# A change to a kernel

A Trainium2 kernel in raw Bass. Each change is traced through the code before it is run; then its result is given, and at the end why.

## The inputs

From the reference program:

~~~python
kernel_name = 'mk_prb_d1_jaxref_r8_d39e0a'
_drawn_inputs = setup_inputs
def setup_inputs(seed: int=0):
    np.random.seed(seed)
    _w = jnp.asarray
    def _L0_attn_setup():
        import jax, jax.numpy as jnp
        import numpy as np
        NUM_BUCKETS = 63
        def _rp_bucket(N):
            rel = jnp.arange(N)[None, :] - jnp.arange(N)[:, None]
            half = NUM_BUCKETS // 2
            return (jnp.clip(rel, -half, half) + half).astype(jnp.int32)
        key = jax.random.key(seed)
        ks = jax.random.split(key, 7)
        B, N, C, H = (4, 128, 128, 16)
        hd = C // H
        g = lambda k, shp, sc: jax.random.normal(k, shp, jnp.float32) * sc
        return {'x': g(ks[0], (B, N, C), 1.0), 'w_qkv': g(ks[1], (3 * C, C), C ** (-0.5)), 'w_proj': g(ks[2], (C, C), C ** (-0.5)), 'b_proj': jnp.zeros((C,), jnp.float32), 'rpe_q_table': g(ks[3], (H, hd, NUM_BUCKETS), 0.02), 'rpe_k_table': g(ks[4], (H, hd, NUM_BUCKETS), 0.02), 'rpe_v_table': g(ks[5], (H, NUM_BUCKETS, hd), 0.02)}
    _L0_attn_in = _L0_attn_setup()
    def _L0_ffn_setup():
        import jax, jax.numpy as jnp
        import numpy as np
        E = 64
        K = 6
        CAP = 64
        ROUTE_SCALE = 1.0
        key = jax.random.key(seed)
        ks = jax.random.split(key, 9)
        B, S, D, I = (2, 128, 128, 88)
        SI = 2 * I
        s = 0.02
        return {'x': jax.random.normal(ks[0], (B, S, D), jnp.float32), 'gate_w': jax.random.normal(ks[1], (E, D), jnp.float32) * s, 'gate_b': jnp.zeros((E,), jnp.float32), 'w1': jax.random.normal(ks[2], (E, I, D), jnp.float32) * s, 'w2': jax.random.normal(ks[3], (E, D, I), jnp.float32) * s, 'w3': jax.random.normal(ks[4], (E, I, D), jnp.float32) * s, 'ws1': jax.random.normal(ks[5], (SI, D), jnp.float32) * s, 'ws2': jax.random.normal(ks[6], (D, SI), jnp.float32) * s, 'ws3': jax.random.normal(ks[7], (SI, D), jnp.float32) * s}
    _L0_ffn_in = _L0_ffn_setup()
    _d = {'L0_attn_x': _L0_attn_in['x'], 'L0_attn_w_qkv': _L0_attn_in['w_qkv'], 'L0_attn_w_proj': _L0_attn_in['w_proj'], 'L0_attn_b_proj': _L0_attn_in['b_proj'], 'L0_attn_rpe_q_table': _L0_attn_in['rpe_q_table'], 'L0_attn_rpe_k_table': _L0_attn_in['rpe_k_table'], 'L0_attn_rpe_v_table': _L0_attn_in['rpe_v_table'], 'L0_ffn_gate_w': _L0_ffn_in['gate_w'], 'L0_ffn_gate_b': _L0_ffn_in['gate_b'], 'L0_ffn_w1': _L0_ffn_in['w1'], 'L0_ffn_w2': _L0_ffn_in['w2'], 'L0_ffn_w3': _L0_ffn_in['w3'], 'L0_ffn_ws1': _L0_ffn_in['ws1'], 'L0_ffn_ws2': _L0_ffn_in['ws2'], 'L0_ffn_ws3': _L0_ffn_in['ws3']}
    _x0 = _d['L0_attn_x']
    _d['L0_attn_x'] = jax.random.normal(jax.random.fold_in(jax.random.key(seed), 1), (4, 1024, 128), dtype=_x0.dtype)
    del _x0
    return _d
def setup_inputs(seed=0):
    import zlib
    import numpy as np
    out = dict(_drawn_inputs(seed))
    spreads = {'L0_attn_b_proj': (0.0, 0.367), 'L0_ffn_gate_b': (0.0, 0.8)}
    factors = {'L0_attn_rpe_q_table': 39.96,
     'L0_attn_rpe_k_table': 64.0,
     'L0_attn_rpe_v_table': 16.493,
     'L0_ffn_gate_w': 8.0,
     'L0_ffn_w1': 8.0,
     'L0_ffn_w2': 8.0,
     'L0_ffn_w3': 8.0,
     'L0_ffn_ws1': 8.0,
     'L0_ffn_ws2': 8.0,
     'L0_ffn_ws3': 8.0}
    for name, (base, spread) in spreads.items():
        noise = np.random.default_rng([zlib.crc32(name.encode()), seed]).standard_normal(out[name].shape)
        drawn = base * np.exp(spread * noise) if base else spread * noise
        out[name] = jnp.asarray(drawn.astype(out[name].dtype))
    for name, factor in factors.items():
        out[name] = (out[name] * factor).astype(out[name].dtype)
    return out
~~~

## The kernel

This version passes the check below. Parts that the changes do not touch are left out, as marked.

~~~python
import concourse.bass as bass
from concourse import mybir
from contextlib import ExitStack
class Sig:
    def __init__(self, sem):
        self.sem = sem
        self.n = 0
class Line:
    def __init__(self):
        self.q = []
        self.seen = {}
    def do(self, f, sig=None, by=1):
# ... lines 13 to 16 left out
        self.q.append(lambda e: f(e).then_inc(sig.sem, by))
        return sig, sig.n
    def dma(self, sig, out, in_):
        return self.do(lambda e: e.dma_start(out, in_), sig, 16)
    def wait(self, sig, n=None):
        n = sig.n if n is None else n
        if n and n > self.seen.get(id(sig), 0):
            self.seen[id(sig)] = n
            self.q.append(lambda e: e.wait_ge(sig.sem, n))
    def after(self, *tokens):
        for t in tokens:
            if t is not None:
                self.wait(*t)
# ... lines 30 to 35 left out
    def carve(self, cols, dt=mybir.dt.float32):
        n = (cols + 1) // 2 if dt is mybir.dt.bfloat16 else cols
        n = (n + 7) // 8 * 8
        v = self.arena[:, self.at:self.at + n]
        self.at += n
        assert self.at <= self.end, (self.at, self.end)
        return (v if dt is mybir.dt.float32 else v.bitcast(dt))[:, 0:cols]
# ... lines 43 to 47 left out
def fused_block(nc, x, w_qkvT, w_qk, w_projT, b_proj, rk, rq, rv, rvL, rvR, gate_wT, gate_b,
# ... lines 49 to 55 left out
    T, NB, H, B = 4096, 32, 16, 4
# ... lines 57 to 61 left out
    EPS = 1e-5
    NEG = -3.0e38
# ... lines 64 to 72 left out
    Vd = scratch("Vd", [H, 128, NB * 8], fp32)
# ... lines 74 to 79 left out
    TX = T + 64
    XNd = scratch("XNd", [TX, 128], fp32)
    Wd = scratch("Wd", [TX * 64, 1], fp32)
# ... lines 83 to 85 left out
    with ctx:
        def sig(name):
            return Sig(ctx.enter_context(nc.semaphore(name)))
        arena = ctx.enter_context(nc.sbuf_tensor("arena", [128, 51 * 1024], fp32))
        psum = ctx.enter_context(nc.psum_tensor("psum", [128, 4096], fp32))
        bank = lambda i: psum[:, 512 * i:512 * i + 512]
        psB, psA = psum[:, 0:1024], [bank(2), bank(3), bank(4)]
        PE, ACTL, DVE, POOL, SP = Line(), Line(), Line(), Line(), Line()
# ... lines 94 to 97 left out
        pool = lambda f: POOL.do(f, oPOOL)
        ev = {}
        whole = Area(arena, 0, 51 * 1024)
        carve = whole.carve
        ident = carve(128)
        wproj = carve(128)
        Sidx = carve(NB * 8, i32).rearrange("p (n k) -> p n k", k=8)
        tokid = carve(NB, i32)
        identb = carve(128, bf16)
        tvl = carve(256).rearrange("p (a n) -> p a n", a=2)
        mx = [carve(48).rearrange("p (n c) -> p n c", c=6) for _ in range(2)]
# ... lines 109 to 112 left out
        dump = [carve(192) for _ in range(2)]
        PVs = [carve(256) for _ in range(2)]
        Vs = carve(NB * 8)
        TK = [carve(3 * 128, bf16).rearrange("p (a n) -> p a n", a=3) for _ in range(2)]
# ... lines 117 to 120 left out
        KLR = [aKLR.carve(2048, bf16).rearrange("p (a n) -> p a n", a=2) for _ in range(3)]
        QS = [aKLR.carve(T, bf16), None]
        K0 = [aKLR.carve(T + 64, bf16), None]
        NSL = 24
# ... lines 125 to 131 stand in the diff
        WB = [aWB.carve(32 * 192).rearrange("p (n c) -> p n c", c=192), None]
        aR1 = whole.area(2048 + 2080)
        QS[1] = aR1.carve(T, bf16)
        K0[1] = aR1.carve(T + 64, bf16)
        aR2 = whole.area(32 * 192)
# ... lines 137 to 143 stand in the diff
        XB = aR3.carve(256)
        W13 = [aR3.carve(704) for _ in range(2)]
        W2 = [aR3.carve(512).rearrange("p (e n) -> p e n", e=4) for _ in range(2)]
        EX = aR3.carve(256)
        HG = aR3.carve(256)
        GG = aR3.carve(256)
        YO = [aR3.carve(512).rearrange("p (e n) -> p e n", e=4) for _ in range(2)]
        Tg = aR3.carve(32, i32)
        Ts = aR3.carve(64, i32)
        Wi = aR3.carve(64, i32)
        ie = aR3.carve(64, i32)
        Wt = aR3.carve(64)
        def again(a, cols):
            start = a.end - cols
            return Area(arena, start, cols)
# ... lines 159 to 165 stand in the diff
        gb = r2.carve(64)
        bp = r2.carve(128)
        n3 = aR3.end - (aR2.end)
        r3 = again(aR3, n3)
        XN = r3.carve(T).rearrange("p (n c) -> p n c", c=128)
        stats = r3.carve(NB * 6).rearrange("p (n c) -> p n c", c=6)
        mv = r3.carve(NB * 2).rearrange("p (n c) -> p n c", c=2)
        rstd = r3.carve(NB)
        eps = r3.carve(1)
        wqkv = r3.carve(384)
        wnat = r3.carve(256).rearrange("p (a n) -> p a n", a=2)
        WF = r3.carve(1024).rearrange("p (a g n) -> p a g n", a=2, g=4)
# ... lines 178 to 180 left out
        tr = r3.carve(2 * 63).rearrange("p (a n) -> p a n", a=2)
        tp = r3.carve(6 * 63, bf16).rearrange("p (a n) -> p a n", a=6)
        tpad = r3.carve(6 * 127, bf16).rearrange("p (a n) -> p a n", a=6)
        VS = again(aDS, T).carve(T).rearrange("p (h n d) -> p h n d", h=H, d=8)
        PC = [Area(arena, aWB.end - 6144 + 3072 * i, 3072).carve(12 * 512, bf16)
              .rearrange("p (t a n) -> p t a n", t=4, a=3) for i in range(2)]
        Rs = again(aP, 3072).carve(4 * 512).rearrange("p (a n) -> p a n", a=4)
        rvs = Area(arena, aP.end - 1024, 1024).carve(63 * 8)
        r0 = again(aWB, 6144)
        T0s = r0.carve(255 * 8)
# ... lines 191 to 197 stand in the diff
        Cp = q3.carve(2048, bf16).rearrange("p (n c) -> p n c", c=64)
        Z = SB.rearrange("p n c -> p (n c)")[:, 0:2048].rearrange("p (n c) -> p n c", c=64)
        KP = RB.rearrange("p n c -> p (n c)")[:, 0:2048].rearrange("p (n c) -> p n c", c=64)
        M8 = q3.carve(256).rearrange("p (n c) -> p n c", c=8)
        Z8 = q3.carve(256).rearrange("p (n c) -> p n c", c=8)
        bad = q3.carve(256).rearrange("p (n c) -> p n c", c=8)
        gm = q3.carve(NB)
        gs = q3.carve(NB)
        e1 = q3.carve(64, i32)
        e1f = q3.carve(64)
        trib = q3.carve(128, bf16)
        oneb = q3.carve(128, bf16)
        trif = q3.carve(128)
        zrow = q3.carve(128)
        sinit = q3.carve(128, i32)
        dX = [sig(f"dma_x{i}") for i in range(8)]
        dIn = [sig(f"dma_in{i}") for i in range(3)]
# ... lines 215 to 252 stand in the diff
            for i in range(4):
                n = 4 * c + i
                t = pe(lambda e, n=n, i=i: e.matmul(bank(5)[:, 128 * i:128 * i + 128], XT[:, 128 * n:128 * n + 128],
                                                    wqkv[:, 256:384], start=True, stop=True, skip_group_check=True))
            ev["pv", c] = t
        def values_out(c):
# ... lines 259 to 278 stand in the diff
            SP.dma(dC, QS[b][72:108, :].rearrange("p (r n) -> p r n", r=4), four(cst[0], 72, 108))
            for lo, hi in ((48, 72), (96, 111)):
                SP.dma(dC, K0[b][lo:hi, 32:32 + T].rearrange("p (r n) -> p r n", r=4), four(cst[1], lo, hi))
            ev["const", b] = SP.dma(dC, TK[b][48:96, :, 0:127],
                                    cst[4, 48:96, 384:768].rearrange("p (a n) -> p a n", a=3)[:, :, 0:127])
        def operand_edges(b):
            POOL.after(ev.get("xtused") if b else None)
            pool(lambda e: e.memset(K0[b][:, 0:32], 0.0))
            ev["edge", b] = pool(lambda e: e.memset(K0[b][:, 32 + T:64 + T], 0.0))
        spare = [(bank(5 + i), sig(f"spare{i}_taken")) for i in range(3)]
        order = [0, 1, 2]
        def next_spare(keep=False):
            i = order.pop(0)
# ... lines 292 to 294 left out
            PE.wait(free)
            return (i, o, free) if keep else (o, free)
        def spares_taken():
            return [(g, g.n) for _, g in spare]
# ... lines 299 to 311 left out
        def rows_of(d, h, first, reps, step, c):
            return bass.AP(tensor=d.tensor, offset=(8 * h * 3 + first) * T + c.start,
                           ap=[[step * T, reps], [3 * T, 8], [1, c.stop - c.start]])
        def load_head(h, b0, b1):
            b = h % 2
            SP.after(ev.get(("B", 32 * (h - 2) + 8 * b1 - 1)), ev.get(("A", 32 * (h - 2) + 8 * b1 - 1)))
            c = slice(1024 * b0, 1024 * b1)
            k = slice(32 + c.start, 32 + c.stop)
# ... lines 320 to 326 stand in the diff
            for r, first, reps in ((0, 0, 3), (3, 0, 2), (5, 0, 1)):
                SP.dma(dK0[b], K0[b][8 * r:8 * r + 8 * reps, k], rows_of(KPd, h, first, reps, 1, c))
            ev["head", h] = SP.dma(dK0[b], K0[b][72:96, k], KFd[8 * h:8 * h + 8, :, c].rearrange("r a n -> (r a) n"))
            ev["headQ", h] = dQS[b], dQS[b].n
        def load_values(h):
            b = h % 2
            SP.after(ev.get(("VB", h - 1)))
            t = SP.dma(dVs, Vs, Vd[h])
            DVE.after(t, ev.get(("PV", 32 * (h - 1) - 1)), ev["ones", b])
            for a in range(2):
                ev["VB", h] = dve(lambda e, a=a: e.tensor_tensor(
                    VB[b][:, a, :, 0:8], Vs.rearrange("p (n d) -> p n d", d=8),
                    tvl[:, a, 8 * h:8 * h + 8].unsqueeze(1).to_broadcast([128, NB, 8]), ALU.add))
        def load_tables(h):
            b = h % 2
            SP.after(ev.get(("OTAB", h - 2)))
            for t, lo, n, w in ((T0d, 0, 128, 255), (TLd, 128, 32, 159), (TRd, 160, 32, 159)):
                src = bass.AP(tensor=t.tensor, offset=h * w * 8, ap=[[8, 128], [1, 8 * n]])
                ev["TT", h] = SP.dma(dTT[b], TT[b][:, lo:lo + n, :].rearrange("p u d -> p (u d)"), src)
        def load_klr(u):
            h, b = divmod(u, 4)
            s, k0 = u % 3, K0[h % 2]
            SP.after(ev.get(("B", 8 * (u - 2) - 1)), ev.get(("A", 8 * (u - 2) - 1)), ev["head", h])
            c = slice(32 + 1024 * b, 32 + 1024 * b + 1024)
            SP.dma(dKLR[s], KLR[s][0:48, :, :], k0[0:48, c].unsqueeze(1).to_broadcast([48, 2, 1024]))
            for a in range(2):
                ev["KLR", u] = SP.dma(dKLR[s], KLR[s][96:108, a, :], k0[72 + 12 * a:84 + 12 * a, c])
        def load_dw(u):
            h, b = divmod(u, 4)
            s = u % 3
            SP.after(ev.get(("B", 8 * (u - 2) - 1)), ev.get(("Af", 16 * (u - 2) - 1)), ev["DWo", h], ev["zero", s])
            for g in range(4):
                v = DWb[32 * g:32 * g + 32, 8 * s * 288:(8 * s + 8) * 288].rearrange("p (n c) -> p n c", c=288)
                src = DWd[h].rearrange("(b n g) (s c) -> b g s n c", b=4, n=8, s=32)[b, g]
                ev["DW", u] = SP.dma(dDW[s], v[:, :, 96 + 32 * g:192 + 32 * g], src)
        def dw_expand(h):
            DVE.after((dTQ, dTQ.n), ev.get(("DWq", h - 1)))
            p = TQ[0:48, 0:96].ap
            src = bass.AP(tensor=TQ.tensor, offset=TQ.offset, ap=[list(p[0])[:1] + [48], [1, 32], [1, 96]])
            ev["TQx", h] = dve(lambda e: e.tensor_copy(TQx[0:48, :, :], src))
        def dw_q(h, s0, ns):
            b = h % 2
            PE.after(ev["head", h], ev["headQ", h], ev["TQx", h], ev["const", b])
# ... lines 370 to 378 left out
        def dw_k(h, k):
            b = h % 2
            PE.wait(dTK[b])
# ... lines 382 to 400 left out
        def otab(h, c):
# ... lines 402 to 407 left out
            for kk in range(2):
                k = 2 * c + kk
                for part in range(2):
                    if part == 1 and not (k < 2 or k > 5):
                        continue
                    for tau in range(4):
# ... lines 414 to 430 left out
                        st = first[tau]
# ... lines 432 to 573 left out
        def dispatch():
# ... lines 575 to 581 left out
            POOL.wait(dSc)
# ... lines 583 to 585 left out
            POOL.wait(dTb)
# ... lines 587 to 631 left out
                def f(c=c):
                    DVE.after(x3)
                    t = dve(lambda e: e.reciprocal(EX[0:88, 64 * c:64 * c + 64], EX[0:88, 64 * c:64 * c + 64]))
                    if c == 3:
                        DVE.after(t, gg, ev.get(("E3", q - 1)))
                        ev["HG", q] = dve(lambda e: e.tensor_tensor(HG[0:88, :], GG[0:88, :], EX[0:88, :], ALU.mult))
                dve_later.append(f)
        def moe3(q):
# ... lines 640 to 649 left out
            for i in range(4):
                POOL.wait(dYa)
                ev["Y", q] = POOL.do(lambda e, i=i: e.indirect_dma_start(
                    out=Yd, out_offset=ix(ap=Ts[0:64, 4 * q + i:4 * q + i + 1], axis=0), in_=YO[q % 2][0:64, i, :],
                    in_offset=None, bounds_check=TX - 1, oob_is_err=True, compute_op=ALU.add), dYa, 16)
        def shared(c, a):
            xs = slice(512 * c, 512 * c + 512)
            PE.after(ev["xt", c], (dIn[2], dIn[2].n))
            o, free = next_spare()
            t = pe(lambda e: e.matmul(o[0:88, :], ws13[:, 88 * a:88 * a + 88], XT[:, xs], start=True, stop=True))
            ACTL.after(t, ev.get(("z", c - 2)))
            s = ACTL.do(lambda e: e.activation(HT[c % 2][0:88, a, :], o[0:88, :], ACT.Silu), free)
            o2, free2 = next_spare()
            t = pe(lambda e: e.matmul(o2[0:88, :], ws13[:, 176 + 88 * a:264 + 88 * a], XT[:, xs], start=True, stop=True))
            ev["xtused"] = t
            DVE.after(s, t)
            ev["ht", c, a] = DVE.do(lambda e: e.tensor_tensor(HT[c % 2][0:88, a, :], o2[0:88, :], HT[c % 2][0:88, a, :], ALU.mult), free2)
        def shared_out(c):
            PE.after(ev["ht", c, 0], ev["ht", c, 1])
            o, free = next_spare()
            for i in range(4):
                for a in range(2):
                    t = pe(lambda e, i=i, a=a: e.matmul(o[:, 128 * i:128 * i + 128], HT[c % 2][0:88, a, 128 * i:128 * i + 128],
# ... lines 673 to 675 left out
            ev["y", c] = DVE.do(lambda e: e.tensor_tensor(
                X[:, 4 * c:4 * c + 4, :], o.rearrange("p (n c) -> p n c", c=128), X[:, 4 * c:4 * c + 4, :], ALU.add), free)
        def gate(i):
            PE.after(ev["xt", 2 * i + 1], (dIn[2], dIn[2].n))
            o, free = next_spare()
            for k in range(8):
# ... lines 682 to 728 stand in the diff
            r = slice(8 * g, 8 * g + 8)
            pe(lambda e: e.matmul(o, trib, Mk[:, r, :].rearrange("p n c -> p (n c)"), start=True, stop=False))
            t = pe(lambda e: e.matmul(o, oneb, Cp[:, r, :].rearrange("p n c -> p (n c)"), start=False, stop=True))
            b3 = o.rearrange("p (n c) -> p n c", c=64)
            DVE.after(t, ev["chain"])
# ... lines 734 to 743 stand in the diff
                    chain(lambda e: e.tensor_scalar(bad[:, :, :], Z8[:, :, :], 0.0, 1.0e6, op0=ALU.is_equal, op1=ALU.mult))
                    chain(lambda e: e.scalar_tensor_tensor(out=Sidx[:, :, :], in0=Z8[:, :, :], scalar=-1.0, in1=bad[:, :, :],
                                                           op0=ALU.add, op1=ALU.add))
                    ev["routed"] = ev["chain"]
            dve_later.append(later)
        xv = x.rearrange("(n p) c -> p n c", p=128)
        SP.dma(dX[0], X[:, 0:4, :], xv[:, 0:4, :])
        for k, o, i in ((0, mk, cmask), (0, tab[:, 0, :], rk), (0, tab[:, 1, :], rq),
                        (0, wnat[:, :, :], w_qk.rearrange("(a p) c -> p a c", p=128)), (0, wqkv, w_qkvT)):
            SP.dma(dIn[k], o, i)
        for i in range(1, 8):
            SP.dma(dX[i], X[:, 4 * i:4 * i + 4, :], xv[:, 4 * i:4 * i + 4, :])
        for k, o, i in ((1, rvs[0:16, :], rv),
                        (2, wg, gate_wT), (2, gb, gate_b.to_broadcast([128, 64])),
                        (2, bp, b_proj.to_broadcast([128, 128])),
                        (2, ws13[:, 0:176], ws1T), (2, ws13[:, 176:352], ws3T),
                        (2, ws2[0:88, 0, :], ws2T[0:88, :]), (2, ws2[0:88, 1, :], ws2T[88:176, :]),
                        (2, tvl[:, 0, :], rvL.to_broadcast([128, 128])), (2, tvl[:, 1, :], rvR.to_broadcast([128, 128])),
                        (2, wproj, w_projT)):
            SP.dma(dIn[k], o, i)
        SP.dma(dC, TQx[48:72, :, :], cst[4, 48:72, 0:96].unsqueeze(1).to_broadcast([24, 32, 96]))
# ... lines 765 to 768 left out
        POOL.after(pool(lambda e: e.memset(ident, 0.0)))
        tIdent = pool(lambda e: e.affine_select(out=ident, in_=ident, pattern=[[-1, 128]],
                                                compare_op=ALU.not_equal, fill=1.0, base=0, channel_multiplier=1))
        for i in range(4):
# ... lines 773 to 779 stand in the diff
        ev["identb"] = dve(lambda e: e.tensor_copy(identb, ident))
        tEps = dve(lambda e: e.memset(eps, EPS))
        POOL.wait(dIn[0])
        tq = pool(lambda e: e.tensor_scalar(tab[:, 1, :], tab[:, 1, :], SCALE, 0.0, op0=ALU.mult, op1=ALU.add))
        ev["tab"] = tq
        POOL.after(tq)
        POOL.after(pool(lambda e: e.tensor_copy(tp[:, 0:2, :], tab[:, :, :])))
        POOL.after(pool(lambda e: e.tensor_tensor(tr[:, :, :], tab[:, :, :], tp[:, 0:2, :], ALU.subtract)))
        POOL.after(pool(lambda e: e.tensor_copy(tp[:, 2:4, :], tr[:, :, :])))
        POOL.after(pool(lambda e: e.tensor_tensor(tp[:, 4:6, :], tr[:, :, :], tp[:, 2:4, :], ALU.subtract)))
# ... lines 790 to 797 stand in the diff
        mkv = mk.rearrange("p (g h s q) -> p g h s q", g=4, h=16, s=2)
        for a in range(2):
            fv = FAB[:, a].rearrange("p g (h s q) -> p g h s q", h=16, s=2)
            for s in range(2):
                col = (0, 62)[s] if a == 0 else (62, 0)[s]
                for g in range(4):
# ... lines 804 to 851 stand in the diff
        pool(lambda e: e.iota(sinit[0:32, :], pattern=[[0, 2], [1, 64]], base=T, channel_multiplier=0))
        t = pool(lambda e: e.memset(zrow, 0.0))
        SP.after(t)
        SP.dma(dInit, SLd.rearrange("(a p) o -> a (p o)", p=128), sinit[0:32, :])
        SP.dma(dInit, XNd[T:TX, :], zrow[0:64, :])
        SP.dma(dInit, Wd[T * 64:TX * 64, :].rearrange("(p n) o -> p (n o)", n=64), zrow[0:64, 0:64])
        ev["init"] = SP.dma(dInit, Yd[T:TX, :], zrow[0:64, :])
        t = pool(lambda e: e.iota(e1, pattern=[[64, 64]], base=1, channel_multiplier=0))
        POOL.after(t)
        pool(lambda e: e.tensor_copy(e1f, e1))
        pool(lambda e: e.memset(oneb, 1.0))
        POOL.after(pool(lambda e: e.memset(trif, 1.0)))
# ... lines 864 to 899 stand in the diff
        POOL.after(t)
        rv3 = rvs[0:16, :].rearrange("p (n d) -> p n d", d=8)
        t0, tl, trr = (v[0:16, :].rearrange("p (n d) -> p n d", d=8) for v in (T0s, TLs, TRs))
        for o, i, z, n in ((t0[:, 96:159, :], rv3, 0, 63), (t0[:, 159:255, :], rv3[:, 62:63, :].to_broadcast([16, 96, 8]), 0, 96),
                           (tl[:, 128:159, :], rv3[:, 0:31, :], 0, 31), (trr[:, 0:31, :], rv3[:, 32:63, :], 62, 31)):
            t = pool(lambda e, o=o, i=i, z=z, n=n: e.tensor_tensor(o, i, rv3[:, z:z + 1, :].to_broadcast([16, n, 8]), ALU.subtract))
        SP.after(t)
        for o, i in ((T0d, T0s), (TLd, TLs), (TRd, TRs)):
            ev["bands"] = SP.dma(dTab, o, i[0:16, :])
# ... lines 909 to 911 left out
        for n in range(-LAG, NT_ + 2):
            na = n + LAG
            b_on, a_on = 0 <= n < NT_, na < NT_
            h, st = divmod(n, 32)
            if n == 0:
                ACTL.after(ev["bands"])
            for half in range(2):
# ... lines 919 to 922 left out
                if dve_later and half == 0:
                    dve_later.pop(0)()
            if na % 8 == 4 and na // 8 + 1 < NU:
                load_klr(na // 8 + 1)
                load_dw(na // 8 + 1)
# ... lines 928 to 934 stand in the diff
                    load_head(h + 2, 0, 3)
                if st == 0 and h + 1 < H:
                    load_head(h + 1, 3, 4)
            if 0 <= n - 1 < NT_:
                pv(n - 1)
            if na % 8 == 1 and 1 <= na // 8 <= NU:
                m_rows(na // 8 - 1)
            if n < 0:
# ... lines 943 to 955 stand in the diff
                    dw_expand(h + 1)
                if st == 3:
                    pend = dw_tasks(h + 1)
                if pend:
# ... lines 960 to 969 stand in the diff
                moe.pop(0)()
        load_tables(H - 1)
        for c in range(4):
            otab(H - 1, c)
        for f in moe:
            f()
            while dve_later:
                dve_later.pop(0)()
        carve = Area(arena, keep_at, 51 * 1024 - keep_at).carve
        ON = carve(T).rearrange("p (b g n) -> p b g n", b=4, g=4)
        RSm = carve(T).rearrange("p (b g n) -> p b g n", b=4, g=4)
        O2 = carve(T).rearrange("p (z n) -> p z n", z=16)
        XO = carve(T).rearrange("p (b n g s) -> p b n g s", b=4, n=8, g=4)
        YR = carve(T).rearrange("p (n c) -> p n c", c=128)
        OU = carve(T).rearrange("p (n c) -> p n c", c=128)
# ... lines 985 to 988 left out
        PE.after(*spares_taken(), ev["P", NT_ - 1], ev["Af", 2 * NT_ - 1])
        for b in range(4):
            for g in range(4):
                SP.dma(dFin[0], ON[:, b, g, :], PVd[:, b, 32 * g:32 * g + 8, :])
                SP.dma(dFin[0], RSm[:, b, g, :], PVd[:, b, 32 * g + 8:32 * g + 9, :].to_broadcast([16, 8, 256]))
        for z in range(16):
            tau, p = divmod(z, 4)
            r0 = 32 * tau + 8 * (3 - p)
            SP.dma(dFin[1], O2[:, z, :], OTd[:, r0:r0 + 8, 256 * p:256 * p + 256])
        SP.dma(dFin[2], YR[:, :, :], Yd[0:T, :].rearrange("(n p) c -> p n c", p=128))
        sFi, sPr, dOut = sig("final_dve"), sig("pe_out"), sig("dma_out")
        DVE.wait(dFin[0])
        DVE.wait(dFin[1])
        for b in range(4):
# ... lines 1003 to 1007 left out
            DVE.wait(sFi)
# ... lines 1009 to 1014 left out
        PE.wait(dIn[2])
        for k in range(8):
            if k % 2 == 0:
                PE.wait(sFi, ev["XO", k // 2])
# ... lines 1019 to 1022 left out
            DVE.wait(sPr, k + 1)
            DVE.wait(dFin[2])
            DVE.do(lambda e, k=k: e.tensor_tensor(OU[:, 4 * k:4 * k + 4, :], bank(k).rearrange("p (n c) -> p n c", c=128),
                                                  YR[:, 4 * k:4 * k + 4, :], ALU.add), sFi)
            SP.wait(sFi)
            SP.dma(dOut, out.rearrange("(n p) c -> p n c", p=128)[:, 4 * k:4 * k + 4, :], OU[:, 4 * k:4 * k + 4, :])
        SP.wait(dOut)
        block = ctx.enter_context(nc.Block())
        @block.sync
        def _(e):
            SP.emit(e)
        @block.scalar
        def _(e):
            ACTL.emit(e)
        @block.vector
        def _(e):
            DVE.emit(e)
        @block.gpsimd
        def _(e):
            POOL.emit(e)
        @block.tensor
        def _(e):
            PE.emit(e)
def _constants():
# ... lines 1047 to 1068 left out
    mask = ((p // 8) == ((q // 8) % 16)) & ((q % 4) == (q // 128))
    return c, mask.astype(np.float32)
def arrays_of(inputs, np, bf16):
    def f(name):
        return np.asarray(inputs["L0_" + name])
    def t(a):
        return np.ascontiguousarray(np.swapaxes(a, -1, -2))
    c, mask = _constants()
# ... lines 1077 to 1110 left out
~~~

## The check

Each version is built for the chip and then run in the instruction-level simulator with its race detector on. The run must end, and the outputs must be finite and agree with the reference within bounds. A version can fail by a data race, a semaphore race, a deadlock, NaN or inf, wrong values, a read of memory that it has not written, or a refusal by the build. The simulator fills memory that was never written with NaN and refuses most reads of bytes that still belong to an earlier tile.

## Change 1, to the kernel above

~~~diff
--- before.py
+++ after.py
@@ -125,7 +125,7 @@
         aDS = whole.area(3072 + NSL * 288 + 96)
         DS = aDS.carve(3072)
         DWb = aDS.carve(NSL * 288 + 96)
-        VB = [carve(2 * NB * 9).rearrange("p (a n c) -> p a n c", a=2, c=9), None]
+        VB = [carve(2 * NB * 9).rearrange("p (a n c) -> p a n c", a=2, c=9) for _ in range(2)]
         aP = whole.area(3072)
         P = [aP.carve(1024) for _ in range(3)]
         aWB = whole.area(32 * 192)
@@ -137,7 +137,6 @@
         WB[1] = aR2.carve(32 * 192).rearrange("p (n c) -> p n c", c=192)
         aR3 = whole.area(51 * 1024 - whole.at)
         TT = [aR3.carve(192 * 8).rearrange("p (u d) -> p u d", d=8) for _ in range(2)]
-        VB[1] = aR3.carve(2 * NB * 9).rearrange("p (a n c) -> p a n c", a=2, c=9)
         OTs = aR3.carve(1024)
         NG = 16
         XG = [aR3.carve(256).rearrange("p (a c) -> p a c", a=2) for _ in range(2)]
@@ -159,7 +158,7 @@
         XT = again(aR1, 4128).carve(T)
         r2 = again(aR2, 6144)
         X = r2.carve(T).rearrange("p (n c) -> p n c", c=128)
-        HT = [a.carve(1024).rearrange("p (a n) -> p a n", a=2) for a in (r2, again(aP, 3072))]
+        HT = [a.carve(1024).rearrange("p (a n) -> p a n", a=2) for a in (r2, again(aWB, 6144))]
         ws13 = r2.carve(352)
         ws2 = r2.carve(256).rearrange("p (a n) -> p a n", a=2)
         wg = r2.carve(64)
@@ -191,7 +190,8 @@
         TLs = r0.carve(159 * 8)
         TRs = r0.carve(159 * 8)
         q3 = again(aR3, n3)
-        LG = q3.carve(2048).rearrange("p (n c) -> p n c", c=64)
+        LG = again(aP, 3072).carve(2048).rearrange("p (n c) -> p n c", c=64)
+        SC = q3.carve(2048).rearrange("p (n c) -> p n c", c=64)
         SB = q3.carve(NB * 66).rearrange("p (n c) -> p n c", c=66)
         RB = q3.carve(NB * 66).rearrange("p (n c) -> p n c", c=66)
         Mk = q3.carve(2048, bf16).rearrange("p (n c) -> p n c", c=64)
@@ -215,38 +215,47 @@
         dPc = [sig(f"dma_pieces{i}") for i in range(2)]
         dVo, dXN, dTab = sig("dma_v_out"), sig("dma_xn_out"), sig("dma_tables_out")
         dC, dW, dInit, dY0 = sig("dma_constant_rows"), sig("dma_w_out"), sig("dma_init"), sig("dma_y_init")
-        def stats_of(c):
-            DVE.wait(dX[c])
-            for n in range(4 * c, 4 * c + 4):
+        def stats_of(*tiles):
+            DVE.wait(dX[tiles[0] // 4])
+            for n in tiles:
                 t = dve(lambda e, n=n: e.bn_stats(out=stats[:, n, :], in_=X[:, n, :]))
             DVE.after(t)
-            for n in range(4 * c, 4 * c + 4):
-                t = dve(lambda e, n=n: e.bn_aggr(out=mv[:, n, :], in_=stats[:, n, :]))
-            ACTL.after(t, tEps)
+            for n in tiles:
+                ev["mv"] = dve(lambda e, n=n: e.bn_aggr(out=mv[:, n, :], in_=stats[:, n, :]))
+        def deviation(c):
+            ACTL.after(ev["mv"], tEps)
             ev["sd", c] = act(lambda e: e.activation(rstd[:, 4 * c:4 * c + 4], mv[:, 4 * c:4 * c + 4, 1], ACT.Sqrt, bias=eps))
-        def norm(c):
-            DVE.after(ev["sd", c])
-            DVE.after(dve(lambda e: e.reciprocal(rstd[:, 4 * c:4 * c + 4], rstd[:, 4 * c:4 * c + 4])))
-            for n in range(4 * c, 4 * c + 4):
+        def norm(*tiles):
+            c = tiles[0] // 4
+            if tiles[0] % 4 == 0:
+                DVE.after(ev["sd", c])
+                ev["rs", c] = dve(lambda e: e.reciprocal(rstd[:, 4 * c:4 * c + 4], rstd[:, 4 * c:4 * c + 4]))
+            DVE.after(ev["rs", c])
+            for n in tiles:
                 ev["xn", c] = dve(lambda e, n=n: e.tensor_scalar(XN[:, n, :], X[:, n, :], mv[:, n, 0:1], rstd[:, n:n + 1],
                                                                  op0=ALU.subtract, op1=ALU.mult))
         def transposes(c):
             PE.after(tIdent, tPs, ev["xn", c], ev.get(("xt", c - 1)))
             for i in range(4):
                 t = pe(lambda e, i=i: e.transpose(bank(0)[:, 128 * i:128 * i + 128], XN[:, 4 * c + i, :], ident))
-            ACTL.after(t)
+            ev["tr", c] = t
+        def transposed(c):
+            ACTL.after(ev["tr", c])
             ev["xt", c] = act(lambda e: e.activation(XT[:, 512 * c:512 * c + 512], bank(0), ACT.Copy))
-        def product(c, t):
-            PE.after(ev["xt", c], ev.get(("r", c - 1, t)))
+        bank_of = lambda k: bank((1, 2, 3, 4, 6, 7)[k % 6])
+        def product(k):
+            c, t = divmod(k, 4)
+            PE.after(ev["xt", c], ev.get(("r", k - 6)))
+            o = bank_of(k)
             if t < 2:
-                ev["pr", c, t] = pe(lambda e: e.matmul(bank(1 + t), wqkv[:, 128 * t:128 * t + 128],
-                                                       XT[:, 512 * c:512 * c + 512], start=True, stop=True))
+                ev["pr", k] = pe(lambda e: e.matmul(o, wqkv[:, 128 * t:128 * t + 128], XT[:, 512 * c:512 * c + 512],
+                                                    start=True, stop=True))
                 return
             PE.after(ev["wf", t - 2])
             by = lambda v: v.rearrange("p (k g s) -> p g k s", g=4, s=32)
             for g in range(4):
-                ev["pr", c, t] = pe(lambda e, g=g: e.matmul(
-                    by(bank(1 + t))[:, g], WF[:, t - 2, g, :], by(XT[:, 512 * c:512 * c + 512])[:, g],
+                ev["pr", k] = pe(lambda e, g=g: e.matmul(
+                    by(o)[:, g], WF[:, t - 2, g, :], by(XT[:, 512 * c:512 * c + 512])[:, g],
                     start=True, stop=True, skip_group_check=True))
         def values(c):
             PE.after(ev.get(("v", c - 1)))
@@ -259,20 +268,21 @@
             ACTL.after(ev["pv", c])
             ev["v", c] = act(lambda e: e.activation(VS[:, :, 4 * c:4 * c + 4, :].rearrange("p h n d -> p n h d"),
                                                     bank(5).rearrange("p (n h d) -> p n h d", n=4, h=16), ACT.Copy))
-        def first_piece(c, t):
-            ACTL.after(ev["pr", c, t])
+        def first_piece(k):
+            c, t = divmod(k, 4)
+            ACTL.after(ev["pr", k])
             if c >= 2:
                 ACTL.wait(dPc[c % 2], 64 * (c // 2))
-            p = act(lambda e: e.activation(PC[c % 2][:, t, 0, :], bank(1 + t), ACT.Copy))
-            DVE.after(p, ev.get(("p3", c - 1, t)))
-            ev["r", c, t] = dve(lambda e: e.tensor_tensor(Rs[:, t, :], bank(1 + t), PC[c % 2][:, t, 0, :], ALU.subtract))
-        def other_pieces(c, t):
-            ACTL.after(ev["r", c, t])
+            p = act(lambda e: e.activation(PC[c % 2][:, t, 0, :], bank_of(k), ACT.Copy))
+            DVE.after(p, ev.get(("p3", k - 4)))
+            ev["r", k] = dve(lambda e: e.tensor_tensor(Rs[:, t, :], bank_of(k), PC[c % 2][:, t, 0, :], ALU.subtract))
+        def other_pieces(k):
+            c, t = divmod(k, 4)
+            ACTL.after(ev["r", k])
             p = act(lambda e: e.activation(PC[c % 2][:, t, 1, :], Rs[:, t, :], ACT.Copy))
             POOL.after(p)
-            p = pool(lambda e: e.tensor_tensor(PC[c % 2][:, t, 2, :], Rs[:, t, :], PC[c % 2][:, t, 1, :], ALU.subtract))
-            ev["p3", c, t] = p
-            SP.after(p)
+            ev["p3", k] = pool(lambda e: e.tensor_tensor(PC[c % 2][:, t, 2, :], Rs[:, t, :], PC[c % 2][:, t, 1, :], ALU.subtract))
+            SP.after(ev["p3", k])
             SP.dma(dPc[c % 2], (QPd, KPd, QFd, KFd)[t][:, :, 512 * c:512 * c + 512], PC[c % 2][:, t])
         def constant_rows(b):
             four = lambda v, lo, hi: v[lo:hi, :].unsqueeze(1).to_broadcast([hi - lo, 4, 1024])
@@ -320,7 +330,7 @@
             for r, first, reps in ((0, 0, 3), (3, 1, 2), (5, 2, 1)):
                 SP.dma(dQS[b], QS[b][8 * r:8 * r + 8 * reps, c], rows_of(QPd, h, first, reps, 0, c))
             SP.dma(dQS[b], QS[b][48:72, c], QFd[8 * h:8 * h + 8, :, c].rearrange("r a n -> (r a) n"))
-            if b1 == 4:
+            if b0 == 0:
                 SP.after(ev.get(("TQx", h - 1)))
                 SP.dma(dTQ, TQ[0:48, 0:127], TQd[h])
                 SP.dma(dTK[b], TK[b][0:48, :, 0:127], TKd[h].unsqueeze(1).to_broadcast([48, 3, 127]))
@@ -682,47 +692,59 @@
                 n = 8 * i + k
                 t = pe(lambda e, n=n, k=k: e.matmul(o[:, 64 * k:64 * k + 64], XT[:, 128 * n:128 * n + 128], wg,
                                                     start=True, stop=True, skip_group_check=True))
-            ACTL.after(t, ev["xnout"])
+            ACTL.after(t, ev["p3", 31])
             ev["lg", i] = ACTL.do(lambda e: e.activation(LG[:, 8 * i:8 * i + 8, :].rearrange("p n c -> p (n c)"), o, ACT.Copy), free)
         def bc(v, n):
             return v.unsqueeze(2).to_broadcast([128, NB, n])
         def chain(f):
             DVE.after(ev.get("chain"))
             ev["chain"] = dve(f)
-        def choose_a():
+        def exponentials():
             DVE.after(*(ev["lg", i] for i in range(4)))
             chain(lambda e: e.tensor_reduce(out=gm, in_=LG[:, :, :], axis=AX.X, op=ALU.max))
             chain(lambda e: e.tensor_tensor(LG[:, :, :], LG[:, :, :], bc(gm, 64), ALU.subtract))
             LGf = LG.rearrange("p n c -> p (n c)")
             ACTL.after(ev["chain"])
             ev["exp"] = act(lambda e: e.activation(LGf, LGf, ACT.Exp))
-        def choose_b():
+        def softmax():
             DVE.after(ev["exp"])
             chain(lambda e: e.tensor_reduce(out=gs, in_=LG[:, :, :], axis=AX.X, op=ALU.add))
             chain(lambda e: e.reciprocal(gs, gs))
-            chain(lambda e: e.tensor_tensor(LG[:, :, :], LG[:, :, :], bc(gs, 64), ALU.mult))
-            chain(lambda e: e.memset(SB[:, :, 64:66], -1.0e30))
-            chain(lambda e: e.tensor_tensor(SB[:, :, 0:64], LG[:, :, :], gb.unsqueeze(1).to_broadcast([128, NB, 64]), ALU.add))
-        def choose_c():
+            POOL.after(ev["chain"], ev["xnout"])
+            for g in range(4):
+                r = slice(8 * g, 8 * g + 8)
+                t = pool(lambda e, r=r: e.tensor_tensor(SC[:, r, :], LG[:, r, :], gs[:, r].unsqueeze(2).to_broadcast([128, 8, 64]),
+                                                        ALU.mult))
+            pool(lambda e: e.memset(SB[:, :, 64:66], -1.0e30))
+            POOL.after(t)
+            for g in range(4):
+                r = slice(8 * g, 8 * g + 8)
+                ev["sb", g] = pool(lambda e, r=r: e.tensor_tensor(SB[:, r, 0:64], SC[:, r, :],
+                                                                  gb.unsqueeze(1).to_broadcast([128, 8, 64]), ALU.add))
+        def best(g):
+            DVE.after(ev["sb", g], ev["chain"])
+            for n in range(8 * g, 8 * g + 8):
+                t = dve(lambda e, n=n: e.max(out=M8[:, n, :], in_=SB[:, n, 0:64]))
+            DVE.after(t)
+            ev["chain"] = dve(lambda e: e.memset(M8[:, 8 * g:8 * g + 8, 6:8], -1.0e30))
+        def chosen(g):
+            r = slice(8 * g, 8 * g + 8)
             DVE.after(ev["chain"])
-            for n in range(NB):
-                ev["chain"] = dve(lambda e, n=n: e.max(out=M8[:, n, :], in_=SB[:, n, 0:64]))
-            chain(lambda e: e.memset(M8[:, :, 6:8], -1.0e30))
-            DVE.after(ev["chain"])
-            for n in range(NB):
-                ev["chain"] = dve(lambda e, n=n: e.match_replace(out=RB[:, n, :], in_to_replace=M8[:, n, :],
-                                                                 in_values=SB[:, n, :], imm_value=NEG))
-            chain(lambda e: e.tensor_tensor(Mk[:, :, :], SB[:, :, 0:64], RB[:, :, 0:64], ALU.not_equal))
-            ev["mask"] = ev["chain"]
-            chain(lambda e: e.tensor_tensor(LG[:, :, :], LG[:, :, :], Mk[:, :, :], ALU.mult))
-            SP.after(ev["chain"])
-            ev["wout"] = SP.dma(dW, Wd[0:T * 64, :].rearrange("(n p e) o -> p n (e o)", p=128, e=64), LG[:, :, :])
-            POOL.after(ev["mask"])
-            t = pool(lambda e: e.memset(Cp[:, 0, :], 0.0))
-            for n in range(1, NB):
-                POOL.after(t)
-                t = pool(lambda e, n=n: e.tensor_tensor(Cp[:, n, :], Cp[:, n - 1, :], Mk[:, n - 1, :], ALU.add))
-            ev["cp"] = t
+            for n in range(8 * g, 8 * g + 8):
+                t = dve(lambda e, n=n: e.match_replace(out=RB[:, n, :], in_to_replace=M8[:, n, :],
+                                                       in_values=SB[:, n, :], imm_value=NEG))
+            DVE.after(t)
+            ev["chain"] = dve(lambda e: e.tensor_tensor(Mk[:, r, :], SB[:, r, 0:64], RB[:, r, 0:64], ALU.not_equal))
+            POOL.after(ev["chain"])
+            t = pool(lambda e: e.tensor_tensor(SC[:, r, :], SC[:, r, :], Mk[:, r, :], ALU.mult))
+            if g == 3:
+                SP.after(t)
+                ev["wout"] = SP.dma(dW, Wd[0:T * 64, :].rearrange("(n p e) o -> p n (e o)", p=128, e=64), SC[:, :, :])
+                t = pool(lambda e: e.memset(Cp[:, 0, :], 0.0))
+                for n in range(1, NB):
+                    POOL.after(t)
+                    t = pool(lambda e, n=n: e.tensor_tensor(Cp[:, n, :], Cp[:, n - 1, :], Mk[:, n - 1, :], ALU.add))
+                ev["cp"] = t
         def place(g):
             PE.after(ev["cp"], ev["tri"])
             o, free = next_spare()
@@ -734,10 +756,10 @@
             a = dve(lambda e: e.scalar_tensor_tensor(out=KP[:, r, :], in0=b3, scalar=64.0, in1=Mk[:, r, :],
                                                      op0=ALU.is_lt, op1=ALU.mult))
             b = DVE.do(lambda e: e.tensor_tensor(Z[:, r, :], b3, e1f.unsqueeze(1).to_broadcast([128, 8, 64]), ALU.add), free)
+            POOL.after(a, b)
+            z = pool(lambda e: e.tensor_tensor(Z[:, r, :], Z[:, r, :], KP[:, r, :], ALU.mult))
             def later():
-                DVE.after(a, b)
-                t = dve(lambda e: e.tensor_tensor(Z[:, r, :], Z[:, r, :], KP[:, r, :], ALU.mult))
-                DVE.after(t)
+                DVE.after(z)
                 for n in range(8 * g, 8 * g + 8):
                     ev["chain"] = dve(lambda e, n=n: e.max(out=Z8[:, n, :], in_=Z[:, n, :]))
                 if g == 3:
@@ -773,7 +795,7 @@
             tPs = dve(lambda e, i=i: e.memset(psum[:, 1024 * i:1024 * i + 1024], 0.0))
         for b in range(2):
             ev["mx"] = pool(lambda e, b=b: e.memset(mx[b].rearrange("p n c -> p (n c)"), NEG))
-        ev["ones", 0] = pool(lambda e: e.memset(VB[0][:, :, :, 8:9], 1.0))
+            ev["ones", b] = pool(lambda e, b=b: e.memset(VB[b][:, :, :, 8:9], 1.0))
         operand_edges(0)
         ev["zero", 0] = pool(lambda e: e.memset(DWb[:, 0:2304], 0.0))
         DVE.after(tIdent)
@@ -790,8 +812,9 @@
         pool(lambda e: e.tensor_copy(tpad[:, :, 32:95], tp[:, :, :]))
         pool(lambda e: e.tensor_copy(tpad[:, :, 0:32], tp[:, :, 0:1].to_broadcast([128, 6, 32])))
         tPad = pool(lambda e: e.tensor_copy(tpad[:, :, 95:127], tp[:, :, 62:63].to_broadcast([128, 6, 32])))
-        stats_of(0)
-        norm(0)
+        stats_of(0, 1, 2, 3)
+        deviation(0)
+        norm(0, 1, 2, 3)
         DVE.wait(dIn[0])
         DVE.after(ev["tab"])
         t = dve(lambda e: e.tensor_scalar(wqkv[:, 0:128], wqkv[:, 0:128], SCALE, None, op0=ALU.mult))
@@ -804,48 +827,58 @@
                     ev["fab"] = dve(lambda e, a=a, s=s, g=g, fv=fv, col=col: e.tensor_scalar(
                         fv[:, g, :, s, :], mkv[:, g, :, s, :], tab[:, a, col:col + 1], (SCALE, 1.0)[a],
                         op0=ALU.mult, op1=ALU.mult))
-        stats_of(1)
+        stats_of(4, 5, 6, 7)
+        deviation(1)
         transposes(0)
+        transposed(0)
         PE.after(ev["fab"])
         for a in range(2):
             t = pe(lambda e, a=a: e.matmul(bank(6 + a), wnat[:, a, :], FAB[:, a].rearrange("p g n -> p (g n)"),
                                            start=True, stop=True))
             ACTL.after(t)
             ev["wf", a] = act(lambda e, a=a: e.activation(WF[:, a].rearrange("p g n -> p (g n)"), bank(6 + a), ACT.Copy))
-        for c in range(8):
-            product(c, 0)
-            product(c, 1)
-            first_piece(c, 0)
-            if c + 1 < 8:
-                norm(c + 1)
-            first_piece(c, 1)
-            product(c, 2)
-            other_pieces(c, 0)
-            first_piece(c, 2)
-            product(c, 3)
-            other_pieces(c, 1)
-            first_piece(c, 3)
-            if c + 1 < 8:
+        product(0)
+        product(1)
+        norm(4, 5, 6, 7)
+        for k in range(33):
+            c, t = divmod(k, 4)
+            if k < 32:
+                first_piece(k)
+            if t == 1 and c < 7:
                 transposes(c + 1)
-            values(c)
-            other_pieces(c, 2)
-            values_out(c)
-            if c + 2 < 8:
-                stats_of(c + 2)
-            other_pieces(c, 3)
-            if c == 0:
+            if k + 2 < 32:
+                if t == 2:
+                    transposed(c + 1)
+                product(k + 2)
+            if t == 3:
+                values(c)
+            if c < 6:
+                n = 4 * c + 8
+                if t < 2:
+                    stats_of(n + 2 * t, n + 2 * t + 1)
+                if t == 1:
+                    deviation(c + 2)
+                if t > 1:
+                    norm(n + 2 * t - 4, n + 2 * t - 3)
+            if t == 0 and c:
+                values_out(c - 1)
+            if k:
+                other_pieces(k - 1)
+            if k == 2:
                 SP.after(tPad)
                 REP_Q = (0, 0, 0, 1, 1, 2)
                 REP_K = (0, 1, 2, 0, 1, 0)
                 for r in range(6):
                     SP.dma(dTab, TQd[:, 8 * r:8 * r + 8, :], tpad[:, 2 * REP_K[r], :])
                     SP.dma(dTab, TKd[:, 8 * r:8 * r + 8, :], tpad[:, 2 * REP_Q[r] + 1, :])
-        for g in range(4):
-            SP.after((dPc[g % 2], dPc[g % 2].n))
-        load_head(0, 0, 4)
-        load_klr(0)
-        SP.after(ev["v", 7])
-        ev["vout"] = SP.dma(dVo, Vd.rearrange("h p n -> p h n"), VS.rearrange("p h n d -> p h (n d)"))
+            if k == 28:
+                SP.after((dTab, dTab.n), (dPc[0], 64 * 3), (dPc[1], 64 * 3))
+                load_head(0, 0, 3)
+                for u in range(3):
+                    load_klr(u)
+                dw_expand(0)
+        SP.after((dPc[0], dPc[0].n), (dPc[1], dPc[1].n))
+        load_head(0, 3, 4)
         ev["xnout"] = SP.dma(dXN, XNd[0:T, :].rearrange("(n p) c -> p n c", p=128), XN[:, :, :])
         POOL.after(ev["pv", 7], ev["xnout"])
         ev["slots"] = pool(lambda e: e.iota(tokid, pattern=[[128, NB]], base=0, channel_multiplier=1))
@@ -864,36 +897,40 @@
         POOL.after(pool(lambda e: e.affine_select(out=trif, in_=trif, pattern=[[1, 128]], compare_op=ALU.is_gt,
                                                   fill=0.0, base=0, channel_multiplier=-1)))
         ev["tri"] = pool(lambda e: e.tensor_copy(trib, trif))
-        POOL.after(ev["vout"])
-        ev["zero", 1] = ev["zero", 2] = pool(lambda e: e.memset(DWb[:, 2304:NSL * 288 + 96], 0.0))
         POOL.after((dIn[2], dIn[2].n), ev["xn", 7])
         for i in range(4):
             ev["bp", i] = pool(lambda e, i=i: e.tensor_tensor(X[:, 8 * i:8 * i + 8, :], X[:, 8 * i:8 * i + 8, :],
                                                               bp.unsqueeze(1).to_broadcast([128, 8, 128]), ALU.add))
-        PE.after(ev["v", 7], ev["wf", 1], *(ev["r", 7, t] for t in range(4)))
+        PE.after(ev["v", 7], ev["wf", 1], ev["r", 31])
         for i in range(4):
             gate(i)
-        choose_a()
+        exponentials()
         todo = []
         for c in range(8):
             todo += [lambda c=c: shared(c, 0), lambda c=c: shared(c, 1)]
             if c:
                 todo.append(lambda c=c: shared_out(c - 1))
         todo.append(lambda: shared_out(7))
-        for f in todo[:3]:
+        for f in todo[:2]:
             f()
-        dw_expand(0)
-        choose_b()
         for f in dw_tasks(0):
             f()
+        softmax()
         load_dw(0)
+        SP.after(ev["v", 7])
+        ev["vout"] = SP.dma(dVo, Vd.rearrange("h p n -> p h n"), VS.rearrange("p h n d -> p h (n d)"))
+        POOL.after(ev["vout"])
+        ev["zero", 1] = ev["zero", 2] = pool(lambda e: e.memset(DWb[:, 2304:NSL * 288 + 96], 0.0))
         load_values(0)
-        for f in todo[3:6]:
+        route = [lambda g=g: best(g) for g in range(4)] + [lambda g=g: chosen(g) for g in range(4)]
+        place_ = [lambda g=g: place(g) for g in range(4)]
+        for f in todo[2:6]:
             f()
-        choose_c()
-        for f in todo[6:10]:
+        for f in route[:3]:
             f()
-        del todo[0:10]
+        for f in todo[6:8]:
+            f()
+        del todo[0:8], route[0:3]
         POOL.after((dPc[0], dPc[0].n), (dPc[1], dPc[1].n), (dIn[1], dIn[1].n))
         for v in (T0s, TLs, TRs):
             t = pool(lambda e, v=v: e.memset(v[0:16, :], 0.0))
@@ -928,7 +965,8 @@
             if n == 0:
                 operand_edges(1)
                 SP.after(ev["xtused"], ev["edge", 1])
-                load_head(1, 0, 4)
+                load_head(1, 0, 3)
+                load_head(1, 3, 4)
                 constant_rows(1)
             if n >= 24 and st in (24, 0):
                 if st == 24 and h + 2 < H:
@@ -943,13 +981,13 @@
                 for f in todo[:2]:
                     f()
                 del todo[:2]
-                if n >= -4:
-                    place(n + 4)
+            if route:
+                route.pop(0)()
+            elif place_ and n >= -2:
+                place_.pop(0)()
             if n == 1:
                 ev["residual"] = SP.dma(dY0, Yd[0:T, :].rearrange("(n p) c -> p n c", p=128), X[:, :, :])
             if n == 12:
-                POOL.after(ev["routed"])
-                ev["ones", 1] = pool(lambda e: e.memset(VB[1][:, :, :, 8:9], 1.0))
                 dispatch()
             if n >= 0 and h + 1 < H:
                 if st == 2:
@@ -960,10 +998,10 @@
                     pend.pop(0)()
                     if st in (6, 8) and pend:
                         pend.pop(0)()
-                if st == 14:
-                    load_tables(h)
                 if st == 18:
                     load_values(h + 1)
+            if st == 13 and h >= 1:
+                load_tables(h - 1)
             if n >= 0 and st in (15, 18, 21, 24) and h >= 1:
                 otab(h - 1, (st - 15) // 3)
             if n >= MOE_FROM and st in MOE_AT and moe:
~~~

### Trace

1. The hunks in order.
 - `VB` becomes two plain carves. `VB[1]` leaves `aR3`, so everything after it there shifts by 576 columns.
 - `HT[1]` moves from `again(aP, 3072)` to `again(aWB, 6144)`.
 - `LG` moves to `again(aP, 3072)`, and a new `SC` takes its place in `q3`.
 - `stats_of`, `norm`, `transposes`, `product`, `first_piece` and `other_pieces` are split and keyed by k. Products rotate over banks 1, 2, 3, 4, 6, 7.
 - `load_head` issues its TQ and TK DMAs when `b0 == 0`.
 - `choose_a/b/c` become `exponentials`, `softmax`, `best` and `chosen`, with some work moved to POOL. `place` multiplies Z on POOL.
 - `ones` for both VB copies is written at the start.
 - The prologue is a loop of 33 trips. Heads and KLR load early at k == 28.
 - `vout` and `zero 1/2` move after `load_dw(0)`. The prologue runs 8 todo entries and 3 route entries.
 - The main loop reorders head 1, route, place and `load_tables`.

2. Product banks. Product 4 uses bank(6), product 5 uses bank(7), and product 6 reuses bank(1). Could products 4 and 5 overwrite the WF products in banks 6 and 7 before ACT reads them? They wait `ev["xt", 1]`. `transposed(1)` is queued on ACT after both WF copies, ACT is in order, and its semaphore increments come on completion. Product 6 waits `ev["r", 0]`, and that DVE read itself waited for the ACT copy. For the last, product 31 uses bank(2) and waits r 25. The rotation holds.

3. Bank 0. `transposes(c+1)` waits `ev["xt", c]`, and `transposed(c+1)` is queued at t == 2, before product(4c+4). Each name exists by its first use. `norm(8, 9)` runs at k=2, after `deviation(2)` at k=1, and `rs` is set on the first half. Stats for tiles 8, 9 come at k=0 and for 10, 11 at k=1. The last, c=5, covers tiles 28 to 31. These close.

4. Early head load. At k=28 SP waits `(dPc[0], 64 * 3), (dPc[1], 64 * 3)`. Each c contributes 4 DMAs of 16, or 64. `dPc[0]` also receives the c=6 DMAs, issued through `other_pieces(27)` before this wait. Could their increments supply the 192? `first_piece(24)` has ACT wait `dPc[0]` at 64*(6//2)=192 before writing PC[0], and the c=6 DMAs follow from it, so 192 is reached by c=0, 2, 4 alone. The c=7 DMAs are not issued yet. Columns 0 to 3071 are c=0 to 5, exactly what blocks 0 to 2 read. `load_klr(2)` reads K0 up to column 32+3072, which is also covered.

5. LG over Rs. Both start at the front of `aP`, 2048 columns each. `rvs` holds the last 1024. The LG copy waits `ev["p3", 31]`. POOL performs its p3 steps in queue order with the reads of Rs, and each earlier slot's p3 semaphore count lies below the last one on oPOOL. Rs is free, and `rvs` is disjoint. Who later writes P over LG lies in left-out lines.

6. HT[1] over PC[0]. `aWB` is 6144 columns. PC[0] takes its columns 0 to 3071, and HT[1] takes columns 0 to 1023. The first HT[1] write is the Silu of `shared(1, 0)`, from `todo[2:6]`. Are the last PC[0] DMAs finished? `dw_tasks(0)` is queued before it, and `dw_q` makes PE wait `ev["head", 0]` and `ev["headQ", 0]`. Those belong to `load_head(0, 3, 4)`, issued after SP waited for all of dPc. PE's following matmul feeds the Silu. This overlap is ordered.

7. HT[1] over T0s. `r0 = again(aWB, 6144)` and `T0s = r0.carve(255 * 8)` start at the same column as HT[1]. T0s covers columns 0 to 2039, rows 0:16. HT[1] covers columns 0 to 1023, rows 0:88. They share 1024 columns on 16 partitions. Before the change HT[1] lay in `aP`, apart from T0s.

 What order holds? todo is s(0,0), s(0,1), s(1,0), s(1,1), out(0), s(2,0), s(2,1), out(1), and so on. The first eight are traced before the T0s code, so ACT writes HT[1], DVE multiplies it and PE reads it in `shared_out(1)`. POOL then runs `POOL.after((dPc[0], ...), (dPc[1], ...), (dIn[1], ...))` and `e.memset(v[0:16, :], 0.0)`.

 Those waits concern piece DMAs and input DMAs, which complete before `shared(1, 0)` rather than after it. Earlier on POOL stand the `softmax` products, waiting on the gs reciprocal and xnout, and the DWb memset, waiting on `vout`. SP issues `vout` after v 7, independently of shared work. The three route entries are `best(0..2)`, which put nothing on POOL. So no POOL wait covers `ev["ht", 1, ...]` or PE's out(1).

8. Is there an order the other way, with ACT waiting for the memset? `shared(1, a)` makes ACT wait for its own matmul and `ev.get(("z", -1))`, which is absent. DVE waits for s and t. PE waits for xt and dIn[2]. None of them names the T0s memset, which is traced later. The memset against the Silu write, the multiply and the matmul read is unordered.

9. The later half. `ev["bands"] = SP.dma(dTab, o, i[0:16, :])` reads T0s. `todo` still holds `shared(3, 0)`, run in the loop while n < 0, and its Silu writes HT[1] again. The bands wait sits at `if n == 0: ACTL.after(ev["bands"])`, after those trips. `ev["z", 1]` would only order it behind out(1). So the DMA read of T0s and the POOL fills of t0 are also unordered against ACT's write of HT[1]. Values in the band table or HT could be damaged too, but the missing order is there on any timing.

10. Remaining places. VS occupies the last 4096 of the 10080 columns of `aDS`, from 5984. DWb slot 0 ends at 3072+2304=5376, so `load_dw(0)` does not reach VS, and the memset of slots 1 and 2 waits for `vout`. `softmax` on POOL uses SBUF only, and SC waits for xnout, which frees XN. In `place`, POOL reads Z and KP after a and b, and `later` waits for z.

11. Weighing. Steps 7 to 9 give HT[1] and T0s the same bytes, with no wait in either direction between POOL or the bands DMA and the ACT, DVE and PE accesses. The separate queues run in parallel unless a semaphore joins them, as the Trainium skill's architecture page says. The forecast is a data race in SBUF reported by the detector, met before any comparison of values.

Verdict before the run: it fails with a data race (chance of passing: 5 in 100).

### Result

The version failed with a data race.

~~~text
RaceCondition: Single-core race (core 0)
READ(Vd) without proper synchronization with prior op WRITE(Vd) that updates dma_v_out to 16, but this READ only waited on dma_v_out >= 0. Both are SDMA packets (numbered per (queue, engine) ring, over the whole run, in the order their producers registered them): prior is packets on HWDGE queue of SP (qSPDynamicHW) engines 0,1,2,3,4,5,6,7,8,9,10,11,12,13,14,15 (#116 on engine 0); current is packets on HWDGE queue of SP (qSPDynamicHW) engines 0,1,2,3,4,5,6,7,8,9,10,11,12,13,14,15 (#117 on engine 0): same ring (engine 0), but no packet from #116 up to (not including) #117 carries DMB, and a bit  [cut]
Prior Instruction I-212 :  SP DMACopy wait:S[act_done]>=89 out=[dt.float32@Vd_set:[[256, 128], [32768, 16], [1, 256]]] in=[dt.float32@arena_set+17376:[[52224, 128], [256, 16], [1, 256]]] queue=qSPDynamicHW mode=Copy oob_is_err=True cce_op=AluOpType.bypass single_packet=False ant_dge_precooked=True  update:S[dma_v_out]+=16
Current Instruction I-213 :  SP DMACopy out=[dt.float32@arena_set+1952:[[52224, 128], [1, 256]]] in=[dt.float32@Vd_set:[[256, 128], [1, 256]]] queue=qSPDynamicHW mode=Copy oob_is_err=True cce_op=AluOpType.bypass single_packet=False ant_dge_precooked=True  update:S[dma_vs]+=16
~~~

## Trying a fix

The message sets the DMA that writes Vd, adding 16 to dma_v_out, against the next SP DMA, which reads Vd into Vs and has waited on dma_v_out for 0 only. Its end is cut. Change 1 moved `vout` directly ahead of `load_values(0)`, whose `SP.after(ev.get(("VB", h - 1)))` finds nothing for h = 0. Only POOL waits for `vout`, and one ring does not order a read after a write. SP needs that wait before the load. Other slips stand in printed lines. Steps 7 to 9 name HT[1] over T0s; the tables fill 4584 of aWB's 6144 columns, so its last 1024 are clear. KLR 1 and 2 are loaded before the loop and again at na = 4 and 12, with no wait between the writes. The `routed` wait before `dispatch()` went with the `ones` memset; whether left-out lines repeat it is unknown.

~~~diff
--- before.py
+++ after.py
@@ -159,5 +159,5 @@
         r2 = again(aR2, 6144)
         X = r2.carve(T).rearrange("p (n c) -> p n c", c=128)
-        HT = [a.carve(1024).rearrange("p (a n) -> p a n", a=2) for a in (r2, again(aWB, 6144))]
+        HT = [a.carve(1024).rearrange("p (a n) -> p a n", a=2) for a in (r2, again(aWB, 1024))]
         ws13 = r2.carve(352)
         ws2 = r2.carve(256).rearrange("p (a n) -> p a n", a=2)
@@ -922,4 +922,5 @@
         POOL.after(ev["vout"])
         ev["zero", 1] = ev["zero", 2] = pool(lambda e: e.memset(DWb[:, 2304:NSL * 288 + 96], 0.0))
+        SP.after(ev["vout"])
         load_values(0)
         route = [lambda g=g: best(g) for g in range(4)] + [lambda g=g: chosen(g) for g in range(4)]
@@ -961,5 +962,6 @@
                     dve_later.pop(0)()
             if na % 8 == 4 and na // 8 + 1 < NU:
-                load_klr(na // 8 + 1)
+                if na // 8 > 1:
+                    load_klr(na // 8 + 1)
                 load_dw(na // 8 + 1)
             if n == 0:
@@ -989,4 +991,5 @@
                 ev["residual"] = SP.dma(dY0, Yd[0:T, :].rearrange("(n p) c -> p n c", p=128), X[:, :, :])
             if n == 12:
+                POOL.after(ev["routed"])
                 dispatch()
             if n >= 0 and h + 1 < H:
~~~

SP now waits for all 16 counts of vout, which depend on v 7 and on nothing later, so no cycle forms. HT[1] takes columns 5120 to 6143 of aWB, over PC[1], whose DMAs end before the head load that PE awaits. KLR blocks 0 to 2 are written once, and block 3 onward stays in the loop. The chief risk is an overlap in the left-out A and B steps: P over LG, or WB over the tail of HT[1]. Chance of passing: 72 in 100.

The patched version passed the check.

The pass confirms that with these four hunks no race or wrong value remains for the check; it was not run on a chip. The `vout` wait cures the reported fault; no hunk was tested alone.

"With no wait between the writes" is false: `load_klr` has SP wait for `ev["head", h]`. That wait is on `dK0` and not on `dKLR`. "On nothing later" is also false: SP queues `vout` behind `load_dw(0)`, which waits for `ev["DWo", h]`. The `routed` hunk guesses at left-out lines.

## Why change 1 failed

The deciding rule is the one on the Trainium skill's DMA page: a shared queue does not order a DMA that reads bytes behind the earlier DMA that writes them, and only the full completion count shows that data has landed.

The same `load_values` lines stand in the passing kernel. There `vout` was issued far earlier, and POOL waited for it before the `bp` adds. SP likely inherited that wait through `shared_out(0)` and `dw_tasks(0)`, but some of those lines are left out. A chip could be harmed too: head 0 could load stale values from HBM (not run).

The trace in hindsight. The trace forecast the right kind of failure from another place. It chose T0s against HT[1] (steps 7 to 9), and step 11 is false in "a data race in SBUF reported by the detector": the reported race is in DRAM. Step 10 followed `vout` only to the POOL memset and never tested `Vd[h]` in `load_values(0)`.

Step 7 says that SP issues `vout` independently of shared work, but SP queues it behind `load_dw(0)`, which waits for `ev["DWo", 0]`, and `dw_tasks(0)` is traced after `shared(0, 0)` and `shared(0, 1)`. That does not order `shared(1, 0)`, which is traced later.

Step 1 is false where it says that everything after `VB[1]` in `aR3` shifts by 576 columns. `aR3` itself now starts 576 columns later, so those tiles keep their columns in the arena; `TT` and the areas between `VB` and `aR3` move.

The T0s overlap of 1024 columns recounts correctly. The patched version lacks it: HT[1] starts at column 5120 of `aWB`, and the tables end at 2040 + 1272 + 1272 = 4584. That race is likely real, but no run reported it or tested its hunk alone. Step 5 left P's later writers open, in left-out lines; the patched version keeps LG there and passed.

To carry over. When a DMA is moved close to a later DMA that reads what it writes, in DRAM or in SBUF, check that the reading DMA's issuing queue waits for the write's full semaphore count, itself or through other work. A shared queue does not order them, and a wait on another engine does so only if the issuing queue in turn waits for work behind that wait.
